# A change to a kernel

A Trainium2 kernel in raw Bass for eight cores. Each change is traced through the code before it is run; then its result is given, and at the end why.

## The inputs

From the reference program:

~~~python
kernel_name = 'mk_recurrent_d1_jaxref_2048_70be0d'
~~~

The reference program's inputs, by name, type and shape, before any split over the cores:

~~~text
L0_attn_x: float32 [4, 4096, 2048]
L0_attn_wq_down: float32 [1536, 2048]
L0_attn_wq_up: float32 [2048, 1536]
L0_attn_wq_rope: float32 [1024, 1536]
L0_attn_q_norm_w: float32 [1536]
L0_attn_wkv_down: float32 [512, 2048]
L0_attn_kv_norm_w: float32 [512]
L0_attn_wkv_up: float32 [4096, 512]
L0_attn_wk_rope: float32 [64, 2048]
L0_attn_wo: float32 [2048, 2048]
L0_ffn_gate_w: float32 [5632, 2048]
L0_ffn_up_w: float32 [5632, 2048]
L0_ffn_down_w: float32 [2048, 5632]
L0_ffn_gate_s: float32 [5632]
L0_ffn_up_s: float32 [5632]
L0_ffn_down_s: float32 [2048]
~~~

## The kernel

This version passes the check below. Parts that the changes do not touch are left out, as marked.

~~~python
import math
import numpy as np
import ml_dtypes
from contextlib import ExitStack
import concourse.bass as bass
import concourse.mybir as mybir
from concourse.bass_utils import run_bass_kernel_spmd
F32 = mybir.dt.float32
BF16 = mybir.dt.bfloat16
AF = mybir.ActivationFunctionType
ALU = mybir.AluOpType
AX = mybir.AxisListType
BF = ml_dtypes.bfloat16
B_, S, D = 4, 4096, 2048
NH, DN, DR, DV = 16, 128, 64, 128
QR, KVR, INTER = 1536, 512, 5632
NDC = D // 128
NRQ = QR // 128
NRKV = KVR // 128
NIC = INTER // 128
SCALE = 1.0 / math.sqrt(DN + DR)
EPS_LN, EPS_RMS = 1e-5, 1e-6
NEG = -1.0e30
THETA = 10000.0
OWN = S // 2
NB = OWN // 128
VS = 132
def _own_rows(par):
    return np.concatenate([np.arange(128) + (2 * i + par) * 128 for i in range(NB)])
def _angles(positions):
    invf = THETA ** (-np.arange(0, DR, 2, dtype=np.float64) / DR)
    ang = np.asarray(positions, dtype=np.float64)[None, :] * invf[:, None]
    return np.cos(ang).astype(np.float32), np.sin(ang).astype(np.float32)
def _tiles(mat, rows, cols):
    r, c = mat.shape
    return np.ascontiguousarray(
        mat.reshape(r // rows, rows, c // cols, cols).transpose(2, 1, 0, 3)
        .reshape(c // cols * rows, r // rows * cols))
def _prep(inputs):
# ... lines 40 to 43 left out
    ev, od = list(range(0, DR, 2)), list(range(1, DR, 2))
# ... lines 45 to 68 left out
    for c in range(8):
        b, par = c // 2, c % 2
        own, oth = _own_rows(par), _own_rows(1 - par)
# ... lines 72 to 76 left out
        m["csq"] = np.ascontiguousarray(np.concatenate([np.tile(cos[:, :OWN], (4, 1)),
                                                        np.tile(sin[:, :OWN], (4, 1))], axis=0))
# ... lines 79 to 86 left out
    def __init__(self, e):
        self.e = e
        self.passed = {}
    def wait_ge(self, sem, n):
        if n > self.passed.get(sem.name, 0):
            self.e.wait_ge(sem, n)
            self.passed[sem.name] = n
class Tally:
    def __init__(self, sem, step=1):
        self.sem, self.step, self.n = sem, step, 0
    def up(self, ins):
        ins.then_inc(self.sem, self.step)
        self.n += self.step
        return self.n
def rank(keys):
    return {k: i + 1 for i, k in enumerate(keys)}
def r3(ap2d, nchunks):
    return ap2d.rearrange("p (a f) -> p a f", a=nchunks)
LAG = 6
NP, NPT = 4, 8
BORDER = [15, 0, 14, 1, 13, 2, 12, 3, 11, 4, 10, 5, 9, 6, 8, 7]
CSEQ = [0, 1, 4, 2, 5, 3, 6, 7]
ENGINES = 5
def build():
    nc = bass.Bass("TRN2", target_bir_lowering=False)
    dt = lambda name, shape, dtype, kind: nc.dram_tensor(name, shape, dtype, kind=kind).ap()
# ... lines 113 to 116 left out
    mask_d = dt("mask", [128, 256], BF16, ein)
# ... lines 118 to 126 left out
    qnw_d = dt("qnw", [128, NRQ], F32, ein)
    kvnw_d = dt("kvnw", [128, NRKV], F32, ein)
# ... lines 129 to 131 left out
    i16_d = dt("ident16", [128, 128], BF16, ein)
    i32_d = dt("ident32", [128, 128], F32, ein)
# ... lines 134 to 142 left out
    with ExitStack() as gctx:
        sbt = lambda n, sh, d: gctx.enter_context(nc.sbuf_tensor(n, sh, d))
        sem = lambda n: gctx.enter_context(nc.semaphore(n))
        sems = lambda n, k: [sem(f"{n}{i}") for i in range(k)]
        i16 = sbt("i16", [128, 128], BF16)
        i32 = sbt("i32", [128, 128], F32)
        ones = sbt("ones", [128, 128], F32)
        mask = sbt("mask_s", [128, 256], BF16)
# ... lines 151 to 154 left out
        right = lambda n, sh, d: gctx.enter_context(nc.sbuf_tensor(n, sh, d, side="right"))
# ... lines 156 to 158 left out
        w1 = wctx.enter_context(nc.sbuf_tensor("w1", [128, NDC * QR], BF16))
# ... lines 160 to 164 left out
        xn = [wctx.enter_context(nc.sbuf_tensor(f"xn{i}", [128, D], BF16)) for i in range(2)]
# ... lines 166 to 169 left out
        def load_rot(e, c):
            for z in range(2):
                e.dma_start(out=rot_tab[c][z], in_=csq_d[z * 128:(z + 1) * 128, c * 512:(c + 1) * 512]).then_inc(csq_in[c // 2], 16)
        wqr_in, wupq_in, wupkv_in = sems("r_wqr_in", 4), sems("r_wupq_in", 2), sems("r_wupkv_in", 2)
        with ExitStack() as ctx:
            sb = lambda n, sh, d: ctx.enter_context(nc.sbuf_tensor(n, sh, d))
            ps = lambda n, sh, d: ctx.enter_context(nc.psum_tensor(n, sh, d))
# ... lines 177 to 196 left out
            ps_kv = [ps(f"ps_kv{i}", [128, 512], F32) for i in range(4)]
            ps_mm = [ps(f"ps_mm{i}", [128, 512], F32) for i in range(3)]
            ps_st = ps("ps_st", [128, 512], F32)
            consts_in, kvw_in, qw_in = sem("a_consts_in"), sem("a_kvw_in"), sems("a_qw_in", 4)
            x_in, xt_in, cs_in = sems("a_x_in", 5), sems("a_xt_in", 4), sems("a_cs_in", 2)
            xn_out, kv_out = sems("a_xn_out", 2), sem("a_kv_out")
            job_done, sum_done = sem("a_job_done"), sem("a_sum_done")
            xn_done, sq_done, add_done = sem("a_xn_done"), sem("a_sq_done"), sem("a_add_done")
            ones_set, ln_set, freed, t_mm = sem("a_ones_set"), sem("a_ln_set"), sem("a_freed"), sem("a_t_mm")
            kro_set, kv_set = sem("a_kro_set"), sem("a_kv_set")
            eps_set, var_set, ln_root, rb_done, n_root = sem("a_eps_set"), sem("a_var_set"), sem("a_ln_root"), sem("a_rb_done"), sem("a_n_root")
            a_chain = sem("a_chain")
            TURNED = (0, 1, 3, 5, 7)
            def sched():
                q = lambda n, *rs: [("job", n, ("q", r)) for r in rs]
                kv = lambda n: [("job", n, ("kv", r)) for r in range(NRKV)] + [("job", n, ("kr", 0)), ("kc", n), ("ka", n)]
                A = lambda n, t: ("L1", n, t)
                B = lambda n, t: ("L2", n, t)
                T = lambda n, t: ("T", n, t)
                def weave(jobs, at):
                    out, j = [], 0
                    for ev_ in jobs:
                        out.append(ev_)
                        if ev_[0] == "job":
                            out += at.get(j, [])
                            j += 1
                    return out
                def foreign(n, m, own):
                    return weave(kv(n), {0: [T(m, 0), B(m, 2)], 1: [T(m, 1), B(m, 3), ("qc", n - 1)], 2: [T(m, 2)],
                                         3: [T(m, 3)], 4: [("xs", m)] if own else []})
                def own(n):
                    at = {3: [A(n + 1, 0)], 4: [B(n + 1, 0)], 5: [A(n + 1, 1)], 6: [B(n + 1, 1)], 7: [A(n + 1, 2)],
                          8: [B(n + 1, 2)], 9: [A(n + 1, 3)], 10: [B(n + 1, 3)], 11: [A(n + 2, 0)], 12: [B(n + 2, 0)],
                          13: [A(n + 2, 1)], 14: [B(n + 2, 1)], 15: [A(n + 2, 2)], 16: [A(n + 2, 3)]}
                    return weave(q(n, *range(6)) + kv(n) + q(n, *range(6, NRQ)), at)
                ev = [A(0, 0), B(0, 0), A(0, 1), T(0, 0), B(0, 1), A(0, 2), T(0, 1), B(0, 2), A(0, 3), T(0, 2), B(0, 3),
                      T(0, 3), A(1, 0), B(1, 0), A(1, 1), B(1, 1)]
                ev += weave(kv(0), {0: [T(1, 0), A(1, 2), B(1, 2)], 1: [T(1, 1), A(1, 3), B(1, 3)], 2: [T(1, 2)],
                                    3: [T(1, 3)]})
                ev += weave(q(0, 0, 1, 2), {0: [("xs", 0)]})
                ev += kv(1)
                ev += weave(q(0, *range(3, NRQ)), {1: [("xs", 1)], 3: [A(2, 0)], 4: [B(2, 0)], 6: [A(2, 1)], 7: [B(2, 1)]})
                ev += weave(q(1, *range(NRQ)), {0: [A(2, 2)], 1: [("qc", 0), B(2, 2)], 2: [A(2, 3)], 3: [B(2, 3)],
                                                5: [A(3, 0)], 6: [B(3, 0)], 8: [A(3, 1)], 9: [B(3, 1)], 10: [A(3, 2)],
                                                11: [A(3, 3)]})
                ev += foreign(2, 3, True) + own(3) + foreign(4, 5, True) + own(5) + foreign(6, 7, False) + kv(7)
                return ev
            EV = sched()
            kinds = lambda *k: [e for e in EV if e[0] in k]
            JOB = rank([(n,) + j for _, n, j in kinds("job")])
            LASTJOB = {n: max(v for k, v in JOB.items() if k[0] == n) for n in range(8)}
            SQ = rank([(n,) + j for _, n, j in kinds("job") if j[0] != "kr"])
            ADD = rank([(n,) + j for _, n, j in kinds("job") if j[0] != "kr" and j[1] > 0])
            RING = []
# ... lines 251 to 254 left out
                    RING += [(ev_[1], "t", 4 * ev_[2] + j) for j in range(4)]
            SLOT = {k: i for i, k in enumerate(RING)}
            TMM = rank([k for k in RING if k[1] == "t"])
            XSLOT = {tt: tt if tt < 5 else tt - 3 if tt < 8 else tt % 2 for tt in range(32)}
            XLAST = {tt: max([p for p in range(tt) if XSLOT[p] == XSLOT[tt]], default=None) for tt in range(32)}
            XCOUNT = {tt: 16 * len([p for p in range(tt + 1) if XSLOT[p] == XSLOT[tt]]) for tt in range(32)}
            XNEXT = {2: (5,), 3: (6,), 4: (7, 8), 5: (9,)}
            XNEXT.update({tt: (tt + 2,) for tt in range(8, 30)})
            SUM = rank(kinds("kc", "qc"))
            XN = rank([(n, t) for _, n, t in kinds("L2")])
            OWNS = [n for n in range(8) if CSEQ[n] < 4]
            FORMER = lambda n: [m for m in range(n + 1) if m not in TURNED and m % 2 == n % 2]
            QSUM = {n: SUM["qc", n] for n in OWNS}
            QIDX = rank(OWNS)
            KVJ = rank([n for _, n, j in kinds("job") if j == ("kv", 0)])
            PASTQ = {n: (0 if k == 0 else QSUM[OWNS[k - 1]]) for k, n in enumerate(OWNS)}
            SQP = {}
            for i, k in enumerate(ADD):
                SQP[k] = max([0] + [ADD[o] for o in list(ADD)[:i] if o[2] % 2 == k[2] % 2])
            def stores(n):
                return 16 * len([m for m in OWNS if m <= n and m % 2 == n % 2])
            def sums_read(g, k):
                g.wait_ge(rb_done, len([v for v in SUM if v[0] == "kc" and SUM[v] <= k]))
                g.wait_ge(n_root, len([v for v in SUM if v[0] == "qc" and SUM[v] <= k]))
            def rows_turned(g, n, t):
                if n in TURNED:
                    g.wait_ge(t_mm, TMM[n, "t", 4 * t + 3])
                else:
                    g.wait_ge(xt_in[t], 16 * len(FORMER(n)))
            def chunk_ready(g, n):
                if n in TURNED:
                    g.wait_ge(freed, SLOT[n, "t", 15] + 1)
                else:
                    for t in range(4):
                        g.wait_ge(xt_in[t], 16 * len(FORMER(n)))
            def place_free(g, n):
                if n >= 2:
                    g.wait_ge(job_done, LASTJOB[n - 2])
                    if n - 2 in OWNS:
                        g.wait_ge(xn_out[n % 2], stores(n - 2))
            def bank(n, job):
                return ps_kv[job[1]] if job[0] == "kv" else ps_mm[SLOT[(n,) + job] % 3]
            @blk.sync
            def a_sync(e):
                g = Gate(e)
                for out_, in_ in ((i16, i16_d), (i32, i32_d), (mask, mask_d), (qnw, qnw_d), (kvnw, kvnw_d)):
                    e.dma_start(out=out_[:], in_=in_).then_inc(consts_in, 16)
                for _, n, t in kinds("L2"):
                    if n in TURNED:
                        continue
                    g.wait_ge(xn_done, XN[n, t])
                    place_free(g, n)
                    e.dma_start_transpose(out=r3(xt[n % 2][:], NDC)[:, :, t * 128:(t + 1) * 128],
                                          in_=xn[(n * 4 + t) % 2][:]).then_inc(xt_in[t], 16)
                for t in range(4):
                    e.wait_ge(xt_in[t], 16 * 3)
                e.nop().then_inc(stage_done, 1)
            @blk.gpsimd
            def a_gp(e):
                g = Gate(e)
                H = NDC * KVR // 4
                for z in range(4):
                    e.dma_start(out=wkvd[:, z * H:(z + 1) * H], in_=wkvd_d[:, z * H:(z + 1) * H]).then_inc(kvw_in, 16)
                e.dma_start(out=wkr[:], in_=wkr_d).then_inc(kvw_in, 16)
                for z in range(4):
                    cols = slice(z * 384, (z + 1) * 384)
                    e.dma_start(out=r3(wqd[:], NDC)[:, :, cols], in_=r3(wqd_d, NDC)[:, :, cols]).then_inc(qw_in[z], 16)
                for ev_ in EV:
                    if ev_[0] == "job":
                        _, n, job = ev_
                        if n == 6 and job == ("kv", 1):
                            g.wait_ge(job_done, JOB[5, "q", 11])
                            e.dma_start(out=wqr[0], in_=wqr_d[0:128, :]).then_inc(wqr_in[0], 16)
                            for i in range(2):
                                e.dma_start(out=wupq[i], in_=wup_d[i * 128:(i + 1) * 128, 1024:2560]).then_inc(wupq_in[i], 16)
                            for i in range(1, 4):
                                e.dma_start(out=wqr[i], in_=wqr_d[i * 128:(i + 1) * 128, :]).then_inc(wqr_in[i], 16)
                        if job[0] == "kr" or job[1] == 0:
                            continue
                        acc = acck if job[0] == "kv" else accq
                        g.wait_ge(sq_done, SQ[(n,) + job])
                        g.wait_ge(add_done, ADD[(n,) + job] - 1)
                        e.tensor_tensor(acc[:], acc[:], sq[job[1] % 2][:], ALU.add).then_inc(add_done, 1)
                    elif ev_[0] == "ka":
                        n = ev_[1]
                        c = CSEQ[n]
                        g.wait_ge(kv_set, 4 * KVJ[n])
                        e.dma_start(out=kvscr[c * 128:(c + 1) * 128, :], in_=kvst[:]).then_inc(kv_out, 16)
                    elif ev_[0] == "xs":
                        n = ev_[1]
                        c = CSEQ[n]
                        chunk_ready(g, n)
                        e.dma_start(out=xnscr[c * 128:(c + 1) * 128, :], in_=xt[n % 2][:]).then_inc(xn_out[n % 2], 16)
                g.wait_ge(xn_out[0], stores(6))
                g.wait_ge(xn_out[1], stores(7))
                g.wait_ge(add_done, len(ADD))
                e.nop().then_inc(stage_done, 1)
            @blk.tensor
            def a_tensor(e):
                g = Gate(e)
                g.wait_ge(consts_in, 80)
                g.wait_ge(ones_set, 1)
                for ev_ in EV:
                    if ev_[0] == "T":
                        _, n, t = ev_
                        g.wait_ge(xn_done, XN[n, t])
                        for j in range(4):
                            k = SLOT[n, "t", 4 * t + j]
                            g.wait_ge(freed, k - 2)
                            for i in range(4):
                                dc = 4 * j + i
                                mm = e.matmul(ps_mm[k % 3][:, i * 128:(i + 1) * 128],
                                              xn[(n * 4 + t) % 2][:, dc * 128:(dc + 1) * 128], i16[:],
                                              start=True, stop=True)
                            mm.then_inc(t_mm, 1)
                    elif ev_[0] == "job":
                        _, n, job = ev_
                        g.wait_ge(kvw_in, 80)
                        chunk_ready(g, n)
                        if job[0] == "q":
                            g.wait_ge(qw_in[job[1] // 3], 16)
                        if job[0] == "kv":
                            g.wait_ge(kv_set, 4 * (KVJ[n] - 1))
                        else:
                            g.wait_ge(freed, SLOT[(n,) + job] - 2)
                        for dc in range(NDC):
                            if job[0] == "kv":
                                wt = wkvd[:, dc * KVR + job[1] * 128:dc * KVR + (job[1] + 1) * 128]
                            elif job[0] == "kr":
                                wt = wkr[:, dc * 128:(dc + 1) * 128]
                            else:
                                wt = wqd[:, dc * QR + job[1] * 128:dc * QR + (job[1] + 1) * 128]
                            mm = e.matmul(bank(n, job)[:], wt, xt[n % 2][:, dc * 512:(dc + 1) * 512],
                                          start=(dc == 0), stop=(dc == NDC - 1))
                        mm.then_inc(job_done, 1)
                    elif ev_[0] == "kc":
                        n = ev_[1]
                        g.wait_ge(add_done, ADD[n, "kv", 3])
                        sums_read(g, SUM[ev_] - 1)
                        e.matmul(ps_st[:], ones[:], acck[:], start=True, stop=True).then_inc(sum_done, 1)
                    elif ev_[0] == "qc":
                        n = ev_[1]
                        g.wait_ge(add_done, ADD[n, "q", 11])
                        sums_read(g, SUM[ev_] - 1)
                        for tt in range(4):
                            mm = e.matmul(ps_st[:, tt:tt + 1], accq[:, tt * 128:(tt + 1) * 128], ones[:, 0:1],
                                          start=True, stop=True)
                        mm.then_inc(sum_done, 1)
                g.wait_ge(job_done, len(JOB))
                g.wait_ge(sum_done, len(SUM))
                e.nop().then_inc(stage_done, 1)
            @blk.vector
            def a_vec(e):
                g = Gate(e)
                chain = Tally(a_chain)
                e.memset(ones[:], 1.0).then_inc(ones_set, 1)
                e.memset(eps[:, 0:1], EPS_LN).then_inc(eps_set, 1)
                e.memset(eps[:, 1:2], EPS_RMS).then_inc(eps_set, 1)
                e.wait_ge(a_chain, chain.up(e.memset(kro[64:128, :], 0.0)))
                g.wait_ge(consts_in, 80)
                for ev_ in EV:
                    if ev_[0] == "L1":
                        _, n, t = ev_
# ... lines 418 to 425 left out
                    elif ev_[0] == "L2":
# ... lines 427 to 430 left out
                        e.scalar_tensor_tensor(ln[sl][:, 1:2], mv[sl][:, 0:1], -1.0, ln[sl][:, 0:1], ALU.mult,
                                               ALU.mult).then_inc(ln_set, 1)
                    elif ev_[0] == "T":
                        _, n, t = ev_
                        place_free(g, n)
                        for j in range(4):
                            k = SLOT[n, "t", 4 * t + j]
                            g.wait_ge(t_mm, TMM[n, "t", 4 * t + j])
                            e.tensor_copy(r3(xt[n % 2][:], NDC)[:, 4 * j:4 * j + 4, t * 128:(t + 1) * 128],
                                          r3(ps_mm[k % 3][:], 4)).then_inc(freed, 1)
                    elif ev_[0] == "job":
                        _, n, job = ev_
                        c = CSEQ[n]
                        bk = bank(n, job)
                        if job[0] == "q":
                            r = job[1]
                            g.wait_ge(xn_done, 8)
                            g.wait_ge(sq_done, SQ[(n,) + job])
                            e.tensor_scalar(qraw[:, r * OWN + c * 512:r * OWN + (c + 1) * 512], bk[:],
                                            qnw[:, r:r + 1], None, ALU.mult, ALU.bypass).then_inc(freed, 1)
                        elif job[0] == "kr":
                            w_ = cs[n % 2]
                            g.wait_ge(job_done, JOB[(n,) + job])
                            g.wait_ge(cs_in[n % 2], 16 * (n // 2 + 1))
                            g.wait_ge(kro_set, n)
                            e.tensor_tensor(rt[0][:], bk[0:64, :], w_[0:64, :], ALU.mult)
                            e.tensor_tensor(rt[1][:], bk[64:128, :], w_[64:128, :], ALU.mult).then_inc(freed, 1)
                            e.wait_ge(freed, SLOT[(n,) + job] + 1)
                            e.tensor_tensor(kro[0:64, c * 512:(c + 1) * 512], rt[0][:], rt[1][:],
                                            ALU.add).then_inc(kro_set, 1)
                    elif ev_[0] == "qc":
# ... lines 462 to 466 left out
                    elif ev_[0] == "ka":
                        n = ev_[1]
                        g.wait_ge(rb_done, KVJ[n])
                        e.wait_ge(a_chain, chain.up(e.reciprocal(rb[:], rb[:])))
                        g.wait_ge(kv_out, 16 * (KVJ[n] - 1))
                        for rc in range(NRKV):
                            e.scalar_tensor_tensor(kvst[:, rc * 512:(rc + 1) * 512], ps_kv[rc][:],
                                                   kvnw[:, rc:rc + 1], rb[:], ALU.mult, ALU.mult).then_inc(kv_set, 1)
                g.wait_ge(kro_set, 8)
                g.wait_ge(kv_set, 32)
                g.wait_ge(freed, len(RING))
                e.nop().then_inc(stage_done, 1)
            @blk.scalar
            def a_scalar(e):
                g = Gate(e)
                def load(tt):
                    row = CSEQ[tt // 4] * 512 + (tt % 4) * 128
                    if XLAST[tt] is not None:
                        g.wait_ge(xn_done, XN[XLAST[tt] // 4, XLAST[tt] % 4])
                    e.dma_start(out=xb[XSLOT[tt]], in_=xk_d[row:row + 128, :]).then_inc(x_in[XSLOT[tt]], 16)
                def load_cs(n):
                    c = CSEQ[n]
                    e.dma_start(out=cs[n % 2][:], in_=csk_d[:, c * 512:(c + 1) * 512]).then_inc(cs_in[n % 2], 16)
# ... lines 490 to 493 left out
                for ev_ in EV:
# ... lines 495 to 499 left out
                    elif ev_[0] == "kc":
                        n = ev_[1]
                        g.wait_ge(sum_done, SUM[ev_])
                        g.wait_ge(kv_set, 4 * (KVJ[n] - 1))
                        e.activation(rb[:], ps_st[:], AF.Sqrt, bias=eps[:, 1:2]).then_inc(rb_done, 1)
                    elif ev_[0] == "qc":
# ... lines 506 to 508 left out
                    elif ev_[0] == "L2":
# ... lines 510 to 512 left out
                        if tt >= 2:
                            rows_turned(g, (tt - 2) // 4, (tt - 2) % 4)
                        g.wait_ge(ln_set, XN[n, t])
                        e.activation(xn[sl][:], xb[XSLOT[tt]], AF.Identity, bias=ln[sl][:, 1:2],
                                     scale=ln[sl][:, 0:1]).then_inc(xn_done, 1)
                        for nx in XNEXT.get(tt, ()):
                            load(nx)
                        if t == 3 and n > 0:
                            g.wait_ge(kro_set, n - 1)
                            load_cs(n)
                    elif ev_[0] == "job":
                        _, n, job = ev_
                        if job[0] == "kr":
                            continue
                        nm, r = job
                        if (n, job) == (6, ("kv", 1)):
                            g.wait_ge(job_done, JOB[5, "q", 11])
                            for c in range(2):
                                load_rot(e, c)
                        if r == 0:
                            dst = acck if nm == "kv" else accq
                            g.wait_ge(sum_done, (SUM["kc", n - 1] if n > 0 else 0) if nm == "kv" else PASTQ[n])
                        else:
                            dst = sq[r % 2]
                            g.wait_ge(add_done, SQP[(n,) + job])
                        g.wait_ge(job_done, JOB[(n,) + job])
                        e.activation(dst[:], bank(n, job)[:], AF.Square,
                                     scale=1.0 / math.sqrt(KVR) if nm == "kv" else 1.0).then_inc(sq_done, 1)
                g.wait_ge(cs_in[0], 16 * 4)
                g.wait_ge(cs_in[1], 16 * 4)
                g.wait_ge(xn_done, 32)
                g.wait_ge(sq_done, len(SQ))
                g.wait_ge(rb_done, 8)
                g.wait_ge(n_root, 4)
                e.nop().then_inc(stage_done, 1)
        hd = [right("hd0", [128, S + 32 * VS + 2 * OWN], BF16), None]
# ... lines 549 to 551 left out
        def head_views(i):
            a, b, c = S, S + 32 * VS, S + 32 * VS + OWN
            kk[i], vv[i], qn[i], qp[i] = hd[i][:, 0:a], hd[i][:, a:b], hd[i][:, b:c], hd[i][:, c:c + OWN]
            gw[i], uw[i] = gu_w[i][:, 0:D], gu_w[i][:, D:2 * D]
# ... lines 556 to 558 left out
        with ExitStack() as ctx:
            sb = lambda n, sh, d: ctx.enter_context(nc.sbuf_tensor(n, sh, d))
            ps = lambda n, sh, d: ctx.enter_context(nc.psum_tensor(n, sh, d))
# ... lines 562 to 572 left out
            PIECES = [("q", 0), ("q", 2), ("k", 0), ("k", 2), ("k", 4), ("k", 6),
                      ("v", 0), ("v", 2), ("v", 4), ("v", 6)]
            NPC = len(PIECES)
            def copied(g, m):
                if m >= 0:
                    g.wait_ge(act_copy if m % 2 == 0 else dve_copy, m // 2 + 1)
            NQ, NM = 2 * NH, NPC * NH
            def number(h, k):
                return 2 * h + k if k < 2 else NQ + 8 * h + k - 2
            def landing(h, k):
                src = ps_p[number(h, k) % 3]
                if k < 6:
                    return stg[k], src[:]
                return r3(stv[k - 6][:], 8)[:, :, 0:128], r3(src[:], 8)
            HALVES = [(h, k) for h in range(NH) for k in range(2)] + [(h, k) for h in range(NH) for k in range(2, NPC)]
            def load_head(e, h, part):
                rows, i = slice(h * 128, (h + 1) * 128), h % 2
                kc, vc, qc = (slice(part * w, (part + 1) * w) for w in (512, 4 * VS, 256))
                e.dma_start(out=kk[i][:, kc], in_=kscr[rows, kc]).then_inc(hd_in[i], 16)
                e.dma_start(out=vv[i][:, vc], in_=vscr[rows, vc]).then_inc(hd_in[i], 16)
                e.dma_start(out=qn[i][:, qc], in_=qscr[rows, qc]).then_inc(hd_in[i], 16)
                if part < 2:
                    row = ((h // 4) * 2 + part) * 128 + 32 * (h % 4)
                    e.dma_start(out=qp[i][part * 32:(part + 1) * 32, :], in_=qpscr[row:row + 32, :]).then_inc(hd_in[i], 16)
            def load_head_0(e):
                e.dma_start(out=qn[0], in_=qscr[0:128, :]).then_inc(hd_in[0], 16)
                for z in range(2):
                    e.dma_start(out=qp[0][z * 32:(z + 1) * 32, :], in_=qpscr[z * 128:z * 128 + 32, :]).then_inc(hd_in[0], 16)
                e.dma_start(out=kk[0], in_=kscr[0:128, :]).then_inc(hd_in[0], 16)
                e.dma_start(out=vv[0], in_=vscr[0:128, :]).then_inc(hd_in[0], 16)
            PARTS_H, WHOLE_H, PARTS_G, WHOLE_G = 16 * (3 * 8 + 2), 16 * 5, 16 * 8, 16 * 2
            def head_count(h):
                return PARTS_H * (h // 2) + (WHOLE_H if h % 2 == 0 else PARTS_H)
            def load_gu_whole(e, i):
                e.dma_start(out=gw[i], in_=gate_d[i * 128:(i + 1) * 128, :]).then_inc(gu_in[i], 16)
                e.dma_start(out=uw[i], in_=up_d[i * 128:(i + 1) * 128, :]).then_inc(gu_in[i], 16)
            def load_gu(e, i, part):
                W, src = (gw, gate_d) if part < 4 else (uw, up_d)
                cols = slice(part % 4 * 512, (part % 4 + 1) * 512)
                e.dma_start(out=W[i % 2][:, cols], in_=src[i * 128:(i + 1) * 128, cols]).then_inc(gu_in[i % 2], 16)
            @blk.sync
            def r_sync(e):
                g = Gate(e)
                xc_next = 0
                for idx, (h, k) in enumerate(HALVES):
                    if (h, k) == (2, 0):
                        g.wait_ge(stage_done, ENGINES)
                        g.wait_ge(kv_out, 16 * 8)
                        for c in range(8):
                            e.dma_start(out=r3(kvcn[:], NRKV)[:, :, c * 512:(c + 1) * 512],
                                        in_=r3(kvscr[c * 128:(c + 1) * 128, :], NRKV)).then_inc(kv_in, 16)
                    kind, c = PIECES[k]
                    copied(g, number(h, k))
# ... lines 626 to 685 left out
            @blk.tensor
            def r_tensor(e):
                g = Gate(e)
                g.wait_ge(freed, len(RING))
                for h, k in HALVES:
                    kind, cc = PIECES[k]
                    m = number(h, k)
                    if k == 0:
                        hg, c0 = h // 4, h % 4
                        g.wait_ge(wqr_in[hg], 16)
                        g.wait_ge(rot_set, 4 * h)
                        for z in range(2):
                            for r in range(NRQ):
                                mm = e.matmul(ps_r[z][:], wqr[hg][:, r * 256 + z * 128:r * 256 + (z + 1) * 128],
                                              qraw[:, r * OWN + c0 * 512:r * OWN + (c0 + 1) * 512],
                                              start=(r == 0), stop=(r == NRQ - 1))
                            mm.then_inc(rot_mm, 1)
                    if m < 2:
                        g.wait_ge(kv_set, 32)
                    elif m == 2:
                        g.wait_ge(rb_done, 8)
                        g.wait_ge(n_root, 4)
                    copied(g, m - 3)
                    W, w_in = (wupq[h % 2], wupq_in[h % 2]) if kind == "q" else (wupkv[h % 2], wupkv_in[h % 2])
                    g.wait_ge(w_in, 16 * (h // 2 + 1))
                    for z in range(2):
                        c = cc + z
                        bk = ps_p[m % 3][:, z * 512:(z + 1) * 512]
                        if kind == "q":
                            for r in range(NRQ):
                                mm = e.matmul(bk, W[:, r * 128:(r + 1) * 128],
                                              qraw[:, r * OWN + c * 512:r * OWN + (c + 1) * 512],
                                              start=(r == 0), stop=(r == NRQ - 1))
                        elif kind == "k":
                            g.wait_ge(kv_in, 16 * 8)
                            for r in range(NRKV):
                                mm = e.matmul(bk, W[:, r * 128:(r + 1) * 128],
                                              kvcn[:, r * S + c * 512:r * S + (c + 1) * 512],
                                              start=(r == 0), stop=(r == NRKV - 1))
                        else:
                            for u in range(4):
                                for r in range(NRKV):
                                    k0 = r * S + (c * 4 + u) * 128
                                    mm = e.matmul(bk[:, u * 128:(u + 1) * 128], kvcn[:, k0:k0 + 128],
                                                  W[:, (4 + r) * 128:(5 + r) * 128],
                                                  start=(r == 0), stop=(r == NRKV - 1))
                    mm.then_inc(piece_mm, 1)
                g.wait_ge(rot_mm, 2 * NH)
                g.wait_ge(piece_mm, NM)
                e.nop().then_inc(stage_done, 1)
            @blk.vector
            def r_vec(e):
                g = Gate(e)
                g.wait_ge(t_mm, len(TMM))
                for t in range(4):
                    g.wait_ge(xt_in[t], 16 * 3)
                for h, k in HALVES:
                    if (h, k) == (1, 0):
                        g.wait_ge(stage_done, ENGINES)
# ... lines 745 to 750 left out
                    if k == 0:
# ... lines 752 to 754 left out
                        E, O = ps_r
# ... lines 756 to 792 left out
        def load_dw(e, q):
            blk_, pc = q // 11, q % 11
            db = blk_ % 4
            e.dma_start(out=dw[q % 4][:], in_=down_d[db * 128:(db + 1) * 128, pc * 2048:(pc + 1) * 2048]).then_inc(
                dw_in[q % 4], 16)
        with ExitStack() as ctx:
            sb = lambda n, sh, d: ctx.enter_context(nc.sbuf_tensor(n, sh, d))
            ps = lambda n, sh, d: ctx.enter_context(nc.psum_tensor(n, sh, d))
# ... lines 801 to 829 left out
            UNITS = []
# ... lines 831 to 835 left out
            NU = len(UNITS)
            PER_H = NU // NH
            LASTU = {h: (h + 1) * PER_H - 1 for h in range(NH)}
            NGU = NIC * 4
            QUARTERS = sorted((max(BORDER.index(4 * z + j) for j in range(4)), z) for z in range(4))
            HDN = [hd[0][:, j * 4096:(j + 1) * 4096] for j in range(3)] + [gu_w[0][:]] + [
                qx[:, j * 4096:(j + 1) * 4096] for j in range(6)] + [rx.bitcast(BF16)[:, 0:4096]]
            hdn_in = sems("d_hdn_in", 11)
            def h_landed(g, t):
                for s_ in range(3):
                    g.wait_ge(h_out[s_], 16 * len(range(s_, t + 1, 3)))
            def load_hdn_whole(e, g2, j):
                e.dma_start(out=HDN[j], in_=hscr[g2 * 128:(g2 + 1) * 128, j * 4096:(j + 1) * 4096]).then_inc(hdn_in[j], 16)
            def load_hdn(e, g2, j, part):
                cols = slice(j * 4096 + part * 1024, j * 4096 + (part + 1) * 1024)
                e.dma_start(out=HDN[j][:, part * 1024:(part + 1) * 1024],
                            in_=hscr[g2 * 128:(g2 + 1) * 128, cols]).then_inc(hdn_in[j], 16)
            def width(i, s_, ns):
                return 512 if s_ < ns - 1 else 128 * (i % 4 + 1)
            def product_time(n):
                _, i, s_, ns, _ = UNITS[n]
                w = width(i, s_, ns)
                return 4 * w + 2 * (w // 128) * 129 + (256 if s_ == ns - 1 else 0)
# ... lines 859 to 884 left out
            EVC = steps()
# ... lines 886 to 975 left out
            def b_tensor(e):
# ... lines 977 to 979 left out
                for ev_ in EVC:
                    if ev_[0] == "S":
# ... lines 982 to 989 left out
                        P = r3(ps_s[n % 2][:], 2)
# ... lines 991 to 1004 left out
                    elif ev_[0] == "PV":
# ... lines 1006 to 1011 left out
                        V = r3(vv[h % 2], 32)
# ... lines 1013 to 1036 left out
            def b_vec(e):
# ... lines 1038 to 1044 left out
                for ev_ in EVC:
# ... lines 1046 to 1060 left out
                    elif ev_[0] == "merge":
                        n = ev_[1]
                        h, i, s_, ns, row = UNITS[n]
                        A = oacc[row % 4]
                        O = ps_o[n % 2]
# ... lines 1066 to 1119 left out
        with ExitStack() as ctx:
            sb = lambda n, sh, d: ctx.enter_context(nc.sbuf_tensor(n, sh, d))
            ps = lambda n, sh, d: ctx.enter_context(nc.psum_tensor(n, sh, d))
# ... lines 1123 to 1132 left out
            def used(g, q):
                b_, j = q // 11, q % 11
                if j == 10:
                    g.wait_ge(d_mm, 8 * b_ + 8)
                else:
                    g.wait_ge(dw_used, 10 * b_ + j + 1)
            def place(k):
                b_, tt = k // 8, k % 8
                row = (b_ // 4) * 1024 + tt * 128
                return slice(row, row + 128), slice((b_ % 4) * 512, (b_ % 4 + 1) * 512)
            @blk.sync
            def c_sync(e):
                g = Gate(e)
                e.wait_ge(stage_done, 3 * ENGINES)
                for k in range(64):
                    rows, cols = place(k)
                    g.wait_ge(fin, k + 1)
                    e.dma_start(out=out_d[rows, cols], in_=yt[k % 8][:]).then_inc(out_out[k % 8], 16)
                for i in range(8):
                    e.wait_ge(out_out[i], 16 * 8)
# ... lines 1153 to 1156 left out
                def load_wo(b_, z):
                    db = b_ % 4
                    g.wait_ge(w_mm, 8 * b_)
                    e.dma_start(out=wo[:, z * 2048:(z + 1) * 2048],
                                in_=wo_d[db * 128:(db + 1) * 128, z * 2048:(z + 1) * 2048]).then_inc(wo_in, 16)
# ... lines 1162 to 1224 left out
                def load_x(k):
                    rows, cols = place(k)
                    g.wait_ge(fin, k - 3)
                    e.dma_start(out=xo[k % 4][:], in_=xk_d[rows, cols]).then_inc(xo_in[k % 4], 16)
                def load_oc(gq):
                    e.dma_start(out=oc[gq % 2][:], in_=oscr[gq * 128:(gq + 1) * 128, :]).then_inc(oc_in[gq % 2], 16)
# ... lines 1231 to 1249 left out
_BUILD_CACHE = {}
def kernel(**inputs):
    maps, metas = _prep(inputs)
    if "nc" not in _BUILD_CACHE:
        _BUILD_CACHE["nc"] = build()
    nc = _BUILD_CACHE["nc"]
    res = run_bass_kernel_spmd(nc, maps, core_ids=list(range(8)))
    y = np.empty((B_, S, D), dtype=np.float32)
    for c in range(8):
        y[c // 2][metas[c]] = res.results[c]["out"]
    return y
~~~

## The check

Each version is built for the chip and then run in the instruction-level simulator with its race detector on. The run must end, and the outputs must be finite and agree with the reference within bounds. A version can fail by a data race, a semaphore race, a deadlock, NaN or inf, wrong values, a read of memory that it has not written, or a refusal by the build. The simulator fills memory that was never written with NaN and refuses most reads of bytes that still belong to an earlier tile.

## Change 1, to the kernel above

~~~diff
--- before.py
+++ after.py
@@ -197,16 +197,17 @@
             ps_kv = [ps(f"ps_kv{i}", [128, 512], F32) for i in range(4)]
             ps_mm = [ps(f"ps_mm{i}", [128, 512], F32) for i in range(3)]
             ps_st = ps("ps_st", [128, 512], F32)
-            consts_in, kvw_in, qw_in = sem("a_consts_in"), sem("a_kvw_in"), sems("a_qw_in", 4)
+            unit_in, consts_in, kvw_in, qw_in = sem("a_unit_in"), sem("a_consts_in"), sem("a_kvw_in"), sems("a_qw_in", 4)
             x_in, xt_in, cs_in = sems("a_x_in", 5), sems("a_xt_in", 4), sems("a_cs_in", 2)
             xn_out, kv_out = sems("a_xn_out", 2), sem("a_kv_out")
             job_done, sum_done = sem("a_job_done"), sem("a_sum_done")
             xn_done, sq_done, add_done = sem("a_xn_done"), sem("a_sq_done"), sem("a_add_done")
-            ones_set, ln_set, freed, t_mm = sem("a_ones_set"), sem("a_ln_set"), sem("a_freed"), sem("a_t_mm")
+            ones_set, ln_set, t_mm = sem("a_ones_set"), sem("a_ln_set"), sem("a_t_mm")
+            freed, freed_act = sem("a_freed"), sem("a_freed_act")
             kro_set, kv_set = sem("a_kro_set"), sem("a_kv_set")
             eps_set, var_set, ln_root, rb_done, n_root = sem("a_eps_set"), sem("a_var_set"), sem("a_ln_root"), sem("a_rb_done"), sem("a_n_root")
             a_chain = sem("a_chain")
-            TURNED = (0, 1, 3, 5, 7)
+            TURNED = tuple(range(8))
             def sched():
                 q = lambda n, *rs: [("job", n, ("q", r)) for r in rs]
                 kv = lambda n: [("job", n, ("kv", r)) for r in range(NRKV)] + [("job", n, ("kr", 0)), ("kc", n), ("ka", n)]
@@ -222,24 +223,26 @@
                             j += 1
                     return out
                 def foreign(n, m, own):
-                    return weave(kv(n), {0: [T(m, 0), B(m, 2)], 1: [T(m, 1), B(m, 3), ("qc", n - 1)], 2: [T(m, 2)],
-                                         3: [T(m, 3)], 4: [("xs", m)] if own else []})
+                    return weave(kv(n), {0: [T(m, 0), B(m, 2)], 1: [T(m, 1), B(m, 3)], 2: [T(m, 2)],
+                                         3: [T(m, 3), ("qc", n - 1)], 4: [("xs", m)] if own else []})
                 def own(n):
-                    at = {3: [A(n + 1, 0)], 4: [B(n + 1, 0)], 5: [A(n + 1, 1)], 6: [B(n + 1, 1)], 7: [A(n + 1, 2)],
-                          8: [B(n + 1, 2)], 9: [A(n + 1, 3)], 10: [B(n + 1, 3)], 11: [A(n + 2, 0)], 12: [B(n + 2, 0)],
+                    at = {2: [A(n + 1, 0)], 3: [B(n + 1, 0)], 4: [A(n + 1, 1)], 5: [B(n + 1, 1), T(n + 1, 0)],
+                          6: [A(n + 1, 2)], 7: [B(n + 1, 2), T(n + 1, 1)], 8: [A(n + 1, 3)], 9: [B(n + 1, 3), T(n + 1, 2)],
+                          10: [T(n + 1, 3)], 11: [A(n + 2, 0)], 12: [B(n + 2, 0)],
                           13: [A(n + 2, 1)], 14: [B(n + 2, 1)], 15: [A(n + 2, 2)], 16: [A(n + 2, 3)]}
                     return weave(q(n, *range(6)) + kv(n) + q(n, *range(6, NRQ)), at)
-                ev = [A(0, 0), B(0, 0), A(0, 1), T(0, 0), B(0, 1), A(0, 2), T(0, 1), B(0, 2), A(0, 3), T(0, 2), B(0, 3),
+                ev = [A(0, 0), B(0, 0), A(0, 1), B(0, 1), T(0, 0), A(0, 2), B(0, 2), T(0, 1), A(0, 3), B(0, 3), T(0, 2),
                       T(0, 3), A(1, 0), B(1, 0), A(1, 1), B(1, 1)]
-                ev += weave(kv(0), {0: [T(1, 0), A(1, 2), B(1, 2)], 1: [T(1, 1), A(1, 3), B(1, 3)], 2: [T(1, 2)],
-                                    3: [T(1, 3)]})
-                ev += weave(q(0, 0, 1, 2), {0: [("xs", 0)]})
+                ev += weave(kv(0), {0: [T(1, 0)], 1: [A(1, 2), B(1, 2)], 2: [T(1, 1)], 3: [A(1, 3), B(1, 3)], 4: [T(1, 2)]})
+                ev += weave(q(0, 0, 1, 2), {0: [("xs", 0)], 1: [T(1, 3)]})
                 ev += kv(1)
                 ev += weave(q(0, *range(3, NRQ)), {1: [("xs", 1)], 3: [A(2, 0)], 4: [B(2, 0)], 6: [A(2, 1)], 7: [B(2, 1)]})
-                ev += weave(q(1, *range(NRQ)), {0: [A(2, 2)], 1: [("qc", 0), B(2, 2)], 2: [A(2, 3)], 3: [B(2, 3)],
-                                                5: [A(3, 0)], 6: [B(3, 0)], 8: [A(3, 1)], 9: [B(3, 1)], 10: [A(3, 2)],
+                ev += weave(q(1, *range(NRQ)), {0: [T(2, 0), A(2, 2)], 1: [("qc", 0), B(2, 2)], 2: [T(2, 1), A(2, 3)], 3: [B(2, 3)],
+                                                4: [T(2, 2)], 5: [A(3, 0), T(2, 3)], 6: [B(3, 0)], 8: [A(3, 1)], 9: [B(3, 1)], 10: [A(3, 2)],
                                                 11: [A(3, 3)]})
-                ev += foreign(2, 3, True) + own(3) + foreign(4, 5, True) + own(5) + foreign(6, 7, False) + kv(7)
+                ev += foreign(2, 3, True) + own(3) + foreign(4, 5, True) + own(5) + foreign(6, 7, False)
+                last = kv(7)
+                ev += [last[4]] + last[:4] + last[5:]
                 return ev
             EV = sched()
             kinds = lambda *k: [e for e in EV if e[0] in k]
@@ -255,6 +258,18 @@
                     RING += [(ev_[1], "t", 4 * ev_[2] + j) for j in range(4)]
             SLOT = {k: i for i, k in enumerate(RING)}
             TMM = rank([k for k in RING if k[1] == "t"])
+            by_act = lambda key: key[1] == "t" and key[2] % 2 == 1
+            FREED = {**rank([k for k in RING if not by_act(k)]), **rank([k for k in RING if by_act(k)])}
+            N_FREED, N_FREED_ACT = len([k for k in RING if not by_act(k)]), len([k for k in RING if by_act(k)])
+            def slot_free(g, k):
+                if k < 0:
+                    return
+                if by_act(RING[k]):
+                    g.wait_ge(freed_act, FREED[RING[k]])
+                else:
+                    g.wait_ge(freed, FREED[RING[k]])
+                    if RING[k][1] == "q":
+                        g.wait_ge(sq_done, SQ[RING[k]])
             XSLOT = {tt: tt if tt < 5 else tt - 3 if tt < 8 else tt % 2 for tt in range(32)}
             XLAST = {tt: max([p for p in range(tt) if XSLOT[p] == XSLOT[tt]], default=None) for tt in range(32)}
             XCOUNT = {tt: 16 * len([p for p in range(tt + 1) if XSLOT[p] == XSLOT[tt]]) for tt in range(32)}
@@ -283,7 +298,8 @@
                     g.wait_ge(xt_in[t], 16 * len(FORMER(n)))
             def chunk_ready(g, n):
                 if n in TURNED:
-                    g.wait_ge(freed, SLOT[n, "t", 15] + 1)
+                    g.wait_ge(freed, FREED[n, "t", 14])
+                    g.wait_ge(freed_act, FREED[n, "t", 15])
                 else:
                     for t in range(4):
                         g.wait_ge(xt_in[t], 16 * len(FORMER(n)))
@@ -297,7 +313,8 @@
             @blk.sync
             def a_sync(e):
                 g = Gate(e)
-                for out_, in_ in ((i16, i16_d), (i32, i32_d), (mask, mask_d), (qnw, qnw_d), (kvnw, kvnw_d)):
+                e.dma_start(out=i16[:], in_=i16_d).then_inc(unit_in, 16)
+                for out_, in_ in ((mask, mask_d), (qnw, qnw_d), (kvnw, kvnw_d), (i32, i32_d)):
                     e.dma_start(out=out_[:], in_=in_).then_inc(consts_in, 16)
                 for _, n, t in kinds("L2"):
                     if n in TURNED:
@@ -307,7 +324,7 @@
                     e.dma_start_transpose(out=r3(xt[n % 2][:], NDC)[:, :, t * 128:(t + 1) * 128],
                                           in_=xn[(n * 4 + t) % 2][:]).then_inc(xt_in[t], 16)
                 for t in range(4):
-                    e.wait_ge(xt_in[t], 16 * 3)
+                    g.wait_ge(xt_in[t], 16 * (8 - len(TURNED)))
                 e.nop().then_inc(stage_done, 1)
             @blk.gpsimd
             def a_gp(e):
@@ -352,7 +369,7 @@
             @blk.tensor
             def a_tensor(e):
                 g = Gate(e)
-                g.wait_ge(consts_in, 80)
+                g.wait_ge(unit_in, 16)
                 g.wait_ge(ones_set, 1)
                 for ev_ in EV:
                     if ev_[0] == "T":
@@ -360,7 +377,7 @@
                         g.wait_ge(xn_done, XN[n, t])
                         for j in range(4):
                             k = SLOT[n, "t", 4 * t + j]
-                            g.wait_ge(freed, k - 2)
+                            slot_free(g, k - 3)
                             for i in range(4):
                                 dc = 4 * j + i
                                 mm = e.matmul(ps_mm[k % 3][:, i * 128:(i + 1) * 128],
@@ -374,9 +391,9 @@
                         if job[0] == "q":
                             g.wait_ge(qw_in[job[1] // 3], 16)
                         if job[0] == "kv":
-                            g.wait_ge(kv_set, 4 * (KVJ[n] - 1))
+                            g.wait_ge(kv_set, 4 * (KVJ[n] - 2) + job[1] + 1)
                         else:
-                            g.wait_ge(freed, SLOT[(n,) + job] - 2)
+                            slot_free(g, SLOT[(n,) + job] - 3)
                         for dc in range(NDC):
                             if job[0] == "kv":
                                 wt = wkvd[:, dc * KVR + job[1] * 128:dc * KVR + (job[1] + 1) * 128]
@@ -411,7 +428,6 @@
                 e.memset(eps[:, 0:1], EPS_LN).then_inc(eps_set, 1)
                 e.memset(eps[:, 1:2], EPS_RMS).then_inc(eps_set, 1)
                 e.wait_ge(a_chain, chain.up(e.memset(kro[64:128, :], 0.0)))
-                g.wait_ge(consts_in, 80)
                 for ev_ in EV:
                     if ev_[0] == "L1":
                         _, n, t = ev_
@@ -433,7 +449,7 @@
                     elif ev_[0] == "T":
                         _, n, t = ev_
                         place_free(g, n)
-                        for j in range(4):
+                        for j in (0, 2):
                             k = SLOT[n, "t", 4 * t + j]
                             g.wait_ge(t_mm, TMM[n, "t", 4 * t + j])
                             e.tensor_copy(r3(xt[n % 2][:], NDC)[:, 4 * j:4 * j + 4, t * 128:(t + 1) * 128],
@@ -445,7 +461,8 @@
                         if job[0] == "q":
                             r = job[1]
                             g.wait_ge(xn_done, 8)
-                            g.wait_ge(sq_done, SQ[(n,) + job])
+                            g.wait_ge(consts_in, 64)
+                            g.wait_ge(job_done, JOB[(n,) + job])
                             e.tensor_scalar(qraw[:, r * OWN + c * 512:r * OWN + (c + 1) * 512], bk[:],
                                             qnw[:, r:r + 1], None, ALU.mult, ALU.bypass).then_inc(freed, 1)
                         elif job[0] == "kr":
@@ -455,7 +472,7 @@
                             g.wait_ge(kro_set, n)
                             e.tensor_tensor(rt[0][:], bk[0:64, :], w_[0:64, :], ALU.mult)
                             e.tensor_tensor(rt[1][:], bk[64:128, :], w_[64:128, :], ALU.mult).then_inc(freed, 1)
-                            e.wait_ge(freed, SLOT[(n,) + job] + 1)
+                            e.wait_ge(freed, FREED[(n,) + job])
                             e.tensor_tensor(kro[0:64, c * 512:(c + 1) * 512], rt[0][:], rt[1][:],
                                             ALU.add).then_inc(kro_set, 1)
                     elif ev_[0] == "qc":
@@ -469,12 +486,13 @@
                         g.wait_ge(rb_done, KVJ[n])
                         e.wait_ge(a_chain, chain.up(e.reciprocal(rb[:], rb[:])))
                         g.wait_ge(kv_out, 16 * (KVJ[n] - 1))
+                        g.wait_ge(consts_in, 64)
                         for rc in range(NRKV):
                             e.scalar_tensor_tensor(kvst[:, rc * 512:(rc + 1) * 512], ps_kv[rc][:],
                                                    kvnw[:, rc:rc + 1], rb[:], ALU.mult, ALU.mult).then_inc(kv_set, 1)
                 g.wait_ge(kro_set, 8)
                 g.wait_ge(kv_set, 32)
-                g.wait_ge(freed, len(RING))
+                g.wait_ge(freed, N_FREED)
                 e.nop().then_inc(stage_done, 1)
             @blk.scalar
             def a_scalar(e):
@@ -520,6 +538,14 @@
                         if t == 3 and n > 0:
                             g.wait_ge(kro_set, n - 1)
                             load_cs(n)
+                    elif ev_[0] == "T":
+                        _, n, t = ev_
+                        place_free(g, n)
+                        for j in (1, 3):
+                            k = SLOT[n, "t", 4 * t + j]
+                            g.wait_ge(t_mm, TMM[n, "t", 4 * t + j])
+                            e.activation(r3(xt[n % 2][:], NDC)[:, 4 * j:4 * j + 4, t * 128:(t + 1) * 128],
+                                         r3(ps_mm[k % 3][:], 4), AF.Copy).then_inc(freed_act, 1)
                     elif ev_[0] == "job":
                         _, n, job = ev_
                         if job[0] == "kr":
@@ -542,6 +568,7 @@
                 g.wait_ge(cs_in[1], 16 * 4)
                 g.wait_ge(xn_done, 32)
                 g.wait_ge(sq_done, len(SQ))
+                g.wait_ge(freed_act, N_FREED_ACT)
                 g.wait_ge(rb_done, 8)
                 g.wait_ge(n_root, 4)
                 e.nop().then_inc(stage_done, 1)
@@ -686,7 +713,9 @@
             @blk.tensor
             def r_tensor(e):
                 g = Gate(e)
-                g.wait_ge(freed, len(RING))
+                g.wait_ge(freed, N_FREED)
+                g.wait_ge(freed_act, N_FREED_ACT)
+                g.wait_ge(sq_done, len(SQ))
                 for h, k in HALVES:
                     kind, cc = PIECES[k]
                     m = number(h, k)
@@ -738,7 +767,7 @@
                 g = Gate(e)
                 g.wait_ge(t_mm, len(TMM))
                 for t in range(4):
-                    g.wait_ge(xt_in[t], 16 * 3)
+                    g.wait_ge(xt_in[t], 16 * (8 - len(TURNED)))
                 for h, k in HALVES:
                     if (h, k) == (1, 0):
                         g.wait_ge(stage_done, ENGINES)
~~~

### Trace

1. Hunks, in order.
   - Semaphores: new `unit_in` and `freed_act`; `TURNED` becomes all eight chunks.
   - `sched()`: `qc` in `foreign` moves after job 3; `T` events are added to `own`, to chunk 0's opening and to `q(1, ...)`; `kv(7)` runs `kr` first.
   - Ring: `by_act`, `FREED`, `N_FREED`, `N_FREED_ACT` and `slot_free` number the releases of the three `ps_mm` banks.
   - `chunk_ready`: waits on both release semaphores.
   - Sync: `i16` on `unit_in`, four constants on `consts_in` (64); transpose waits become `16 * (8 - len(TURNED))` = 0.
   - Tensor: `unit_in` 16; `slot_free(g, k - 3)`; the kv wait becomes `4 * (KVJ[n] - 2) + job[1] + 1`.
   - Vector: start wait on `consts_in` dropped; `T` evicts j 0 and 2; the `q` evacuation waits `job_done` instead of `sq_done`; `kr` uses `FREED`; `ka` waits `consts_in` 64.
   - Scalar: new `T` branch for j 1 and 3, plus an end wait.
   - Second stage: `r_tensor` and `r_vec` entry waits.

2. Constants. Matmul transposes read `i16`, loaded under `unit_in`, 16 before any tensor work. The other four loads add 64. The printed uses of `qnw` and `kvnw` each follow `g.wait_ge(consts_in, 64)`. Readers of `i32` and `mask` are not printed in this stage. The counts agree.

3. kv banks. Can a job overwrite `ps_kv[r]` before the earlier chunk's `ka` reads it? For the second chunk `KVJ` = 2, r = 0 waits `kv_set` 1 and r = 3 waits 4. `ka` increments once per `rc` in that order, so r + 1 is exactly the read of bank r. For the first chunk the value is at most 0. For the last, 24 + r + 1. The earlier Square of that bank precedes `ka` through `sq_done`, `add_done`, `sum_done` and `rb_done`. Closed.

4. New operand of ScalarE: `AF.Copy` from `ps_mm` (F32) into `xt` (BF16, SBUF). ScalarE may read PSUM, and the 2-byte output lands in SBUF, not PSUM. The 3-D views match the vector copy's, 4 by 128. `chunk_ready` waits `FREED[n, "t", 14]` on `freed` and `FREED[n, "t", 15]` on `freed_act`; each engine increments in its own order, so all sixteen groups are covered.

5. Row buffers. L2 of tile tt waits `rows_turned` for tt - 2, so each `T` must stand earlier on the tensor queue than whatever waits for that L2. Opening: B(0,2) follows T(0,0), B(0,3) follows T(0,1), B(1,0) follows T(0,2), B(1,1) follows T(0,3). kv(0): T(1,0) then B(1,2); T(1,1) then B(1,3). q(0): T(1,3) before B(2,1). q(1): T(2,0) before B(2,2), T(2,1) before B(2,3), T(2,2) before B(3,0), T(2,3) before B(3,1). `own(3)`: B(4,2) at 7 after T(4,0) at 5; B(5,1) at 14 after T(4,3) at 10. No row-buffer cycle appears.

6. The dropped `sq_done` wait in the vector `q` branch. Scalar's Square and vector's `tensor_scalar` may now read one `ps_mm` bank together, since both wait only `job_done`. No bytes are written, and reuse is covered by `slot_free`, which takes `freed` and then `g.wait_ge(sq_done, SQ[RING[k]])`. The Trainium skill's PSUM page, however, says two different engines on one bank and quadrant collide, reads against reads included. This stays a possible bank conflict, dependent on timing and on whether the detector counts two reads.

7. That same line makes a ring bank depend on scalar's Square. Can scalar be held there by something later on the tensor queue? The `r == 0` Square writes `accq` and waits `PASTQ[n]`. `OWNS` is [0, 1, 3, 5], because `CSEQ` is below 4 for those n. So `PASTQ[1]` = `QSUM[0]` = `SUM["qc", 0]`. Sum events begin kc 0, kc 1, qc 0, hence the value 3: Square of q(1, 0) waits `sum_done` 3.

8. Tensor order there comes from `weave(q(1, *range(NRQ)), {0: [T(2, 0), A(2, 2)], 1: [("qc", 0), B(2, 2)], ...`. Items at index 0 follow job 0, so the order is q(1,0), T(2,0), q(1,1), qc 0. Put q(1,0) in ring position k. T(2,0) then takes k+1, k+2, k+3 and k+4, and q(1,1) takes k+5. The loop building `RING` is partly left out, but the printed `SLOT` lookups require q and t keys, and its printed line gives four entries per `T` event. kv jobs use `ps_kv`.

9. T(2,0) by hand.
   - j = 0 calls `slot_free(k - 2)`, which is q(0,10).
   - j = 1 calls `slot_free(k - 1)`, q(0,11). Both are chunk 0 jobs, and their Squares precede q(1,0) on scalar.
   - j = 2 calls `slot_free(k)`, and `RING[k]` is q(1,0). It is no `t` entry, so the call waits `freed` and, as `RING[k][1] == "q"`, `sq_done` for q(1,0).

   That increment comes only from the Square of step 7, which waits `sum_done` 3. Its source is `mm.then_inc(sum_done, 1)` in the tensor's `qc` branch, two events later on the same tensor queue. Tensor waits on scalar, and scalar on a later tensor instruction.

10. Could another route break the cycle? `sum_done` has no other printed increment than the `kc` and `qc` branches of tensor. kc 2 is later still. `Gate` cannot skip the wait, since this `SQ` value exceeds every earlier one passed. Bank k cannot be replaced by another: k+3 and k agree modulo 3. Before the change only q(1,1) stood between q(1,0) and qc 0; it took position k+1 and needed k-2, which explains why that order ran. The scalar `T` branch for T(2,0) comes after the stuck Square, so it offers no escape.

11. Other first Squares. q(3,0) waits qc 1, which now follows kv 3 in `foreign(2, 3, True)`, ahead of `own(3)` on tensor. q(5,0) waits qc 3 inside `foreign(4, 5, True)`, likewise earlier. Chunk 0 has `PASTQ` 0. Only chunk 1 forms the cycle.

12. The remaining changes. In `kv(7)` the `kr` bank needs `chunk_ready` and a ring release, both from earlier events; `LASTJOB` takes a maximum, so order does not disturb it. `place_free` for T(2,0) needs `LASTJOB[0]` and one `xs` store, both issued earlier. `r_tensor` now waits both release semaphores and `sq_done`, covering bank reuse in the next stage. Zero-valued transpose waits are skipped by `Gate`.

13. Weighing. The double read of a bank in step 6 is timing-dependent and modifies no data. The cycle in steps 7 to 10 holds on every schedule: tensor stops at T(2,0) j = 2, scalar at the Square of q(1,0), and neither can move. The forecast is a deadlock in the first stage, with the step 6 bank conflict as the lesser possibility.

Verdict before the run: it deadlocks (chance of passing: 3 in 100).

### Result

The version failed with a data race.

~~~text
PsumBankConflict: PSUM bank conflict (core 0): DVE READ(ps_mm2) and the earlier Activation READ(ps_mm2) both use PSUM bank 6, partitions 0-31, and nothing orders them: the earlier instruction is Activation instruction #48 and engine DVE is only synchronized with Activation instructions through #47.
Prior Instruction I-3422 : ACT Activation out=[dt.float32@accq_set:[[512, 128], [1, 512]]] in=[dt.float32@ps_mm2_set:[[512, 128], [1, 512]], 0, 1, 0] func=ActivationFunctionType.Square  update:S[a_sq_done]++1
Current Instruction I-2718 : DVE TensorScalarPtr out=[dt.bfloat16@qx_set:[[24576, 128], [1, 512]]] in=[dt.float32@ps_mm2_set:[[512, 128], [1, 512]], dt.float32@qnw_s_set:[[12, 128], [1, 1]]] op0=AluOpType.mult reverse0=False op1=AluOpType.bypass reverse1=False apply_transpose=False is_tensor_scalar_addr=False is_scalar_tensor_tensor=False is_tensor_tensor_scan=False negate_second_output=False  update:S[a_freed]++1
~~~

## Trying a fix

Step 6 names it: ACT I-3422, `Square`, and DVE I-2718, `tensor_scalar`, both read `ps_mm2`, bank 6. The vector `q` branch must again wait `sq_done`, the line at fault. Steps 7 to 10 also hold: `T(2, 0)` must follow `("qc", 0)`, which frees the Square of q(1,0).

~~~diff
--- before.py
+++ after.py
@@ -238,5 +238,5 @@
                 ev += kv(1)
                 ev += weave(q(0, *range(3, NRQ)), {1: [("xs", 1)], 3: [A(2, 0)], 4: [B(2, 0)], 6: [A(2, 1)], 7: [B(2, 1)]})
-                ev += weave(q(1, *range(NRQ)), {0: [T(2, 0), A(2, 2)], 1: [("qc", 0), B(2, 2)], 2: [T(2, 1), A(2, 3)], 3: [B(2, 3)],
+                ev += weave(q(1, *range(NRQ)), {0: [A(2, 2)], 1: [("qc", 0), T(2, 0), B(2, 2)], 2: [T(2, 1), A(2, 3)], 3: [B(2, 3)],
                                                 4: [T(2, 2)], 5: [A(3, 0), T(2, 3)], 6: [B(3, 0)], 8: [A(3, 1)], 9: [B(3, 1)], 10: [A(3, 2)],
                                                 11: [A(3, 3)]})
@@ -463,5 +463,5 @@
                             g.wait_ge(xn_done, 8)
                             g.wait_ge(consts_in, 64)
-                            g.wait_ge(job_done, JOB[(n,) + job])
+                            g.wait_ge(sq_done, SQ[(n,) + job])
                             e.tensor_scalar(qraw[:, r * OWN + c * 512:r * OWN + (c + 1) * 512], bk[:],
                                             qnw[:, r:r + 1], None, ALU.mult, ALU.bypass).then_inc(freed, 1)
~~~

Every `q` bank is now read by scalar, then vector, and only then released. Before `qc` 0 the tensor queue needs only chunk 0 releases; `T(2, 0)` then needs q(1,0) after `sum_done` 3 is reachable, and still precedes `B(2, 2)`. Ring counts follow the event list. The remaining risk is a fault in left-out stage code that the first race hid, or a missed wait around the new scalar copies; the printed waits show none. Chance of passing: 85 in 100.

The patched version passed the check.

The patched version passed, though not on a chip. Restoring `sq_done` cures the race and gives up letting the two `q` reads overlap. No run tested the move of `T(2, 0)` alone; moving `("qc", 0)` ahead of it would also serve. The `sq_done` wait in `slot_free` is now redundant. The forecast's "needs only chunk 0 releases" holds for the ring slots that q(1,0) and q(1,1) reuse, but not for all of the tensor queue before `qc` 0. `chunk_ready` also waits for chunk 1's `T` releases, and earlier q(0, ...) jobs reuse slots of chunk 1's `T` and `kr` events.

## Why change 1 failed

The deciding rule, from the message and the Trainium skill's PSUM page, is that two engines in one bank and quadrant conflict even when both only read. Before the change, `g.wait_ge(sq_done, SQ[(n,) + job])` kept vector's read behind the Square. A chip is exposed too: that page measured ScalarE-read against VectorE-read raising `PSUM_COLLISION`, with mostly wrong data for colliding readers. On a chip this kernel was not run.

The trace in hindsight. Step 6 found the right pair but discounted it: "This stays a possible bank conflict, dependent on timing and on whether the detector counts two reads." Step 13 ranked it as "the lesser possibility". The page cited in step 6 says reads against reads collide, and the message reports missing order ("nothing orders them"), not observed overlap. Both waits on `job_done` showed that missing order on every schedule.

Step 1 also misread the diff: chunk 0's opening gained no `T` event. Its four were only reordered, and of chunk 1's four, T(1,0) stayed after job 0 and the other three were moved within `kv(0)` and on to `q(0, ...)`.

The ranking also skipped a question of sequence. Counting T, `kr` and `q` in event order gives `q(0,0)` slot 29, and 29 % 3 = 2, so it is likely the reported bank's job. It comes before T(2,0), slots 47 to 50, so the conflict is met before the cycle of steps 7 to 10.

That cycle recounts correctly: slot 49 needs slot 46, `q(1,0)`, whose Square waits for a sum that comes later on the tensor queue. No run showed it, since the first stopped at the race and the patched version lacks it: T(2,0) now follows `qc` 0. With `sq_done` restored in the vector branch, dropping that wait from `slot_free` would not break the cycle, since `freed` for a `q` bank again follows the Square; changing the order of the events did.

To carry over. When a change moves one engine's wait from another engine's completion to their common producer, check whether both then read one PSUM bank and quadrant unordered, since two reads conflict there. When two faults look certain, place each in event order before ranking them.
